# A change to a kernel

A Trainium2 kernel in Tile for eight cores. Each change is traced through the code before it is run; then its result is given, and at the end why.

## The inputs

From the reference program:

~~~python
kernel_name = 'mk_early_fusion_d1_tok_img1024_r4_550f61'
~~~

The reference program's inputs, by name, type and shape, before any split over the cores:

~~~text
x: bfloat16 [16, 3, 256, 256]
txt: bfloat16 [16, 128, 256]
L0_tok_scharr: bfloat16 [2, 1, 3, 3]
L0_attn_qkv_w: bfloat16 [768, 256]
L0_attn_qkv_b: bfloat16 [768]
L0_attn_proj_w: bfloat16 [256, 256]
L0_attn_proj_b: bfloat16 [256]
L0_ffn_gate_w: bfloat16 [8, 256]
L0_ffn_gate_b: bfloat16 [8]
L0_ffn_w1: bfloat16 [8, 256, 352]
L0_ffn_b1: bfloat16 [8, 352]
L0_ffn_w3: bfloat16 [8, 256, 352]
L0_ffn_b3: bfloat16 [8, 352]
L0_ffn_w2: bfloat16 [8, 352, 256]
L0_ffn_b2: bfloat16 [8, 256]
L0_ffn_sw1: bfloat16 [256, 352]
L0_ffn_sb1: bfloat16 [352]
L0_ffn_sw3: bfloat16 [256, 352]
L0_ffn_sb3: bfloat16 [352]
L0_ffn_sw2: bfloat16 [352, 256]
L0_ffn_sb2: bfloat16 [256]
~~~

## The kernel

This version passes the check below.

~~~python
from contextlib import nullcontext
import math
import numpy as np
import ml_dtypes
import concourse.bass as bass
from concourse import mybir
from concourse.replica_groups import get_cc_xor_peer_info
from concourse.dve_ops import TENSOR_TENSOR_REDUCE
BF = mybir.dt.bfloat16
F32 = mybir.dt.float32
FR = mybir.dt.float32r
F16 = mybir.dt.float16
I32 = mybir.dt.int32
U16 = mybir.dt.uint16
U32 = mybir.dt.uint32
AF = mybir.ActivationFunctionType
OP = mybir.AluOpType
AX = mybir.AxisListType
SHARD = ("core_a", "core_b", "hbm")
E, D, H, HEADS = 8, 256, 352, 16
HT = [(0, 128), (128, 128), (224, 128)]
CAP = 384
SUM_RECIP_MIN, SUM_RECIP_MAX = 1e-30, 1e25
ENGINES = (mybir.EngineType.PE, mybir.EngineType.Activation, mybir.EngineType.DVE)
SCHEDULE = """
t0 t1 t0 wa f0 t1 f0 f0 f1 f0 f1 f0 f0 f1 wb f0 f1 f1 f1 f0 f0 f0 f1 f0 f1
f1 f0 f1 f0 f1 f0 f1 e0 e0 f1 e0 f1 e0 e0 e0 e0 e0 e0 e0 e0 e1 e1 e0 e1 e1 e1 e1 e1 e1 e1 e1 e1 e1
"""
PITCH = 392
ROUND16 = 1.5 * 2.0 ** 27
SLOPES = [(2.0 ** -0.5) ** k for k in range(1, 17)]
GRAY = (0.2989, 0.587, 0.114)
def input_shard_spec():
    return {"x": (SHARD, None, None, None), "txt": (SHARD, None, None)}
def _consts():
    bf = ml_dtypes.bfloat16
    p = np.arange(128)
    ident = np.eye(128, dtype=np.float32)
    eu = (p[None, :] == p[:, None] + 1).astype(np.float32)
    el = (p[None, :] == p[:, None] - 1).astype(np.float32)
    par = (p // 16) % 2
    before = (p[:, None] < p[None, :]).astype(np.float32)
    cb = np.concatenate([ident, eu, el, before, np.ones((128, 128))], axis=1).astype(bf)
    ch = np.concatenate([np.tile(p % 16, (128, 1)), np.tile(16 * np.arange(192), (128, 1))], axis=1).astype(np.float16)
    c = np.arange(192)
    rel = (p[:, None] - c[None, :]).astype(np.float32)
    ok = (rel <= 0) & (rel > -64)
    alibi = np.stack([np.where(ok, 4.0 * sl * rel, -1e30) for sl in SLOPES], axis=1).astype(bf)
    masks = np.stack([1.0 - par, par], axis=1).astype(np.float32)
    low = (p[:, None] % 16 == p[None, :] % 16).astype(np.float32)
    high = 1.0 * (p[:, None] // 16 == np.arange(8)[None, :])
    tok = (p[:, None] + 128 * np.arange(3)[None, :])
    base = np.tile(CAP * np.arange(8), (128, 1))
    iota8 = np.tile(np.arange(8), (128, 1))
    cf = np.concatenate([masks, ident, low, high, tok, base, iota8], axis=1).astype(np.float32)
    return cb, cf, ch, alibi.reshape(128, -1)
def kernel(tc, ins, outs):
    nc = tc.nc
    out = outs[0]
    cb_np, cf_np, ch_np, al_np = _consts()
    al_d = nc.inline_tensor(al_np, name="al")
    ch_d = nc.inline_tensor(ch_np, name="ch")
    cb_d = nc.inline_tensor(cb_np, name="cb")
    cf_d = nc.inline_tensor(cf_np, name="cf")
    with (
        tc.sbuf_pool(name="const", bufs=1) as cp,
        tc.sbuf_pool(name="work", bufs=2) as wp,
        tc.psum_pool(name="ps", bufs=6) as pp,
        tc.psum_pool(name="acc", bufs=1) as ap_,
    ):
        def ps(dtype=F32, cols=512):
            return pp.tile([128, cols], dtype, name="ps", tag="ps")
        half = cp.tile([128, 3], F32, name="half")
        nc.gpsimd.memset(half[:], -0.5)
        nc.scalar.preload_act_table_set("natural_log_exp_and_others")
        sc = cp.tile([128, 18], BF, name="sc")
        nc.scalar.dma_start(sc[:], ins["L0_tok_scharr"][:, :, :, :].rearrange("a b c d -> (a b c d)").partition_broadcast(128))
        cb = cp.tile([128, cb_np.shape[1]], BF, name="cbt")
        nc.scalar.dma_start(cb[:], cb_d[:, :])
        tokb = wp.tile([128, 7680], BF, name="tokb", tag="P1", bufs=1)
        xin = tokb[:, 0:3072].rearrange("p (b c n) -> p b c n", b=2, c=3)
        mats = tokb[:, 3072:7680].bitcast(FR).rearrange("p (a b n) -> p a b n", a=3, b=6)
        for b in range(2):
            nc.sync.dma_start(xin[:, b], ins["x"][b].rearrange("c (p t) w -> p c (t w)", t=2))
        cfull = cp.tile([128, cf_np.shape[1]], F32, name="cft")
        nc.scalar.dma_start(cfull[:], cf_d[:, :])
        ch = cp.tile([128, 320], F16, name="cht")
        nc.scalar.dma_start(ch[:], ch_d[:, :])
        txt = cp.tile([128, 2, 256], BF, name="txt")
        nc.sync.dma_start(txt[:], ins["txt"][:, :, :].rearrange("b p d -> p b d"))
        qkvw = cp.tile([128, 6, 256], BF, name="qkvw")
        nc.sync.dma_start(qkvw[:], ins["L0_attn_qkv_w"][:, :].rearrange("(o p) d -> p o d", p=128))
        W = cp.tile([128, HEADS, 192], BF, name="W")
        nc.sync.dma_start(W[:].rearrange("p h n -> p (h n)"), al_d[:, :])
        qkvb = cp.tile([6, 128], BF, name="qkvb")
        nc.sync.dma_start(qkvb[:], ins["L0_attn_qkv_b"][:].rearrange("(o p) -> o p", p=128))
        bvb = cp.tile([128, 256], BF, name="bvb")
        nc.sync.dma_start(bvb[:], ins["L0_attn_qkv_b"][512:768].partition_broadcast(128))
        projw = cp.tile([128, 2, 256], BF, name="projw")
        nc.sync.dma_start(projw[:], ins["L0_attn_proj_w"][:, :].rearrange("(o p) d -> p o d", p=128))
        pbb = cp.tile([128, 256], BF, name="pbb")
        nc.sync.dma_start(pbb[:], ins["L0_attn_proj_b"][:].partition_broadcast(128))
        gatew = cp.tile([8, 256], BF, name="gatew")
        nc.sync.dma_start(gatew[:], ins["L0_ffn_gate_w"][:, :])
        gbb = cp.tile([128, 8], BF, name="gbb")
        nc.sync.dma_start(gbb[:], ins["L0_ffn_gate_b"][:].partition_broadcast(128))
        bias = cp.tile([128, 352], BF, name="bias")
        nc.gpsimd.memset(bias[:], 0.0)
        nc.sync.dma_start(bias[0:8], ins["L0_ffn_b1"][:, :])
        nc.sync.dma_start(bias[8:16], ins["L0_ffn_b3"][:, :])
        nc.sync.dma_start(bias[16:17], ins["L0_ffn_sb1"][:].unsqueeze(0))
        nc.sync.dma_start(bias[17:18], ins["L0_ffn_sb3"][:].unsqueeze(0))
        b2a = cp.tile([9, 256], BF, name="b2a")
        nc.sync.dma_start(b2a[0:8], ins["L0_ffn_b2"][:, :])
        nc.sync.dma_start(b2a[8:9], ins["L0_ffn_sb2"][:].unsqueeze(0))
        w1 = cp.tile([128, 9, 2, 352], BF, name="w1")
        w3 = cp.tile([128, 9, 2, 352], BF, name="w3")
        w2 = cp.tile([128, 9, 3, 256], BF, name="w2")
        nc.sync.dma_start(w1[:, 8], ins["L0_ffn_sw1"][:, :].rearrange("(c p) h -> p c h", p=128))
        nc.sync.dma_start(w3[:, 8], ins["L0_ffn_sw3"][:, :].rearrange("(c p) h -> p c h", p=128))
        nc.sync.dma_start(w2[:, 8, 0:2], ins["L0_ffn_sw2"][0:256, :].rearrange("(c p) d -> p c d", p=128))
        nc.gpsimd.memset(w2[0:32, :, 2], 0.0)
        nc.sync.dma_start(w2[32:128, 8, 2], ins["L0_ffn_sw2"][256:352, :])
        for e0 in range(0, 8, 2):
            nc.sync.dma_start(w1[:, e0:e0 + 2], ins["L0_ffn_w1"][e0:e0 + 2].rearrange("e (c p) h -> p e c h", p=128))
            nc.sync.dma_start(w3[:, e0:e0 + 2], ins["L0_ffn_w3"][e0:e0 + 2].rearrange("e (c p) h -> p e c h", p=128))
            for e in (e0, e0 + 1):
                nc.sync.dma_start(w2[:, e, 0:2], ins["L0_ffn_w2"][e, 0:256].rearrange("(c p) d -> p c d", p=128))
            nc.sync.dma_start(w2[32:128, e0:e0 + 2, 2], ins["L0_ffn_w2"][e0:e0 + 2, 256:352].rearrange("e p d -> p e d"))
        ident, eu, el = cb[:, 0:128], cb[:, 128:256], cb[:, 256:384]
        before, ones = cb[:, 384:512], cb[:, 512:640]
        iota16, iotahi = ch[:, 0:128], ch[:, 128:320]
        cf = cfull[:]
        low, high, tok = cf[:, 130:258], cf[:, 258:266], cf[:, 266:269]
        base8, iota8 = cf[:, 269:277], cf[:, 277:285]
        msk, identf = cf[:, 0:2], cf[:, 2:130]
        s3 = cp.tile([128, 2, 3, 3], BF, name="s3")
        nc.vector.tensor_scalar(s3[:].rearrange("p a b c -> p (a b c)"), sc[:], 0.5, None, OP.mult)
        tmpm = wp.tile([128, 2, 6, 128], F32, name="tmpm", tag="P0", bufs=1)
        def bm(eng, dst, m, i):
            eng.tensor_tensor(
                dst.rearrange("p (a b) m -> p a b m", a=2),
                m.unsqueeze(1).unsqueeze(1).broadcast_to([128, 2, 3, 128]),
                s3[:, :, i, :].unsqueeze(3).broadcast_to([128, 2, 3, 128]),
                OP.mult)
        bm(nc.vector, mats[:, 0], ident, 1)
        bm(nc.vector, mats[:, 1], ident, 2)
        bm(nc.gpsimd, tmpm[:, 0], eu, 0)
        bm(nc.vector, mats[:, 2], ident, 0)
        bm(nc.gpsimd, tmpm[:, 1], el, 2)
        nc.vector.tensor_tensor(mats[:, 1], mats[:, 1], tmpm[:, 0], OP.add)
        nc.vector.tensor_tensor(mats[:, 2], mats[:, 2], tmpm[:, 1], OP.add)
        wT = cp.tile([128, 2, 768], BF, name="wT")
        pT = cp.tile([128, 2, 256], BF, name="pT")
        gT = cp.tile([128, 2, 8], FR, name="gT")
        qb = cp.tile([128, 6], F32, name="qb")
        bT = cp.tile([128, 3, 18], F32, name="bT")
        gray = cp.tile([128, 2, 2, 258], FR, name="gray")
        nc.gpsimd.memset(gray[:, :, :, 0:1].bitcast(F32), 0.0)
        nc.gpsimd.memset(gray[:, :, :, 257:258].bitcast(F32), 0.0)
        hres = cp.tile([128, 2, 3, 256], F32, name="hres")
        def tokenize(b):
            g0 = wp.tile([128, 512], F32, name="g0", bufs=1)
            nc.scalar.mul(g0[:], xin[:, b, 0], GRAY[0])
            g1 = wp.tile([128, 512], F32, name="g1", bufs=1)
            nc.vector.scalar_tensor_tensor(g1[:], xin[:, b, 1], GRAY[1], g0[:], OP.mult, OP.add)
            nc.vector.scalar_tensor_tensor(
                gray[:, b, :, 1:257], xin[:, b, 2].rearrange("p (t w) -> p t w", t=2), GRAY[2],
                g1[:].rearrange("p (t w) -> p t w", t=2), OP.mult, OP.add)
            yield
            for po in range(2):
                cv = ps()
                first = True
                for c in range(2):
                    for pi in range(2):
                        kind = 0 if pi == po else (1 if po == 0 else 2)
                        for dj in range(3):
                            nc.tensor.matmul(cv[:, c * 256:(c + 1) * 256], mats[:, kind, c * 3 + dj],
                                             gray[:, b, pi, dj:dj + 256], start=first,
                                             stop=(pi == 1 and dj == 2), skip_group_check=True)
                            first = False
                nc.vector.tensor_reduce(hres[:, b, po], cv[:].rearrange("p (c w) -> p w c", c=2), AX.X, OP.add,
                                        apply_absolute_value=True)
            nc.gpsimd.tensor_copy(hres[:, b, 2], txt[:, b])
        def layernorm(src, dst, tag):
            st = wp.tile([128, 3, 6], F32, name="st" + tag, tag="st")
            mv = wp.tile([128, 3, 2], F32, name="mv" + tag, tag="mv")
            for t_ in range(3):
                nc.vector.bn_stats(st[:, t_], src[:, t_])
                nc.vector.bn_aggr(mv[:, t_], st[:, t_])
            rs = wp.tile([128, 3], F32, name="rs" + tag, tag="rs")
            nc.gpsimd.tensor_scalar(rs[:], mv[:, :, 1], 1e-5, None, OP.add)
            nc.gpsimd.tensor_tensor(rs[:], rs[:], half[:], OP.pow)
            for t_ in range(3):
                nc.vector.tensor_scalar(dst[:, t_], src[:, t_], mv[:, t_, 0:1], rs[:, t_:t_ + 1], OP.subtract, OP.mult)
        h2 = cp.tile([128, 2, 3, 256], F32, name="h2")
        xn2T = cp.tile([128, 2, 384, 2], BF, name="xn2T")
        rwT = cp.tile([9, 2, 384], BF, name="rwT")
        nc.vector.memset(rwT[:], 1.0)
        rwk = cp.tile([128, 2, 2, 3, 2], F32, name="rwk")
        idxA = cp.tile([128, 2, 192], U16, name="idxA")
        idxB = cp.tile([128, 2, 96], U16, name="idxB")
        cnt = cp.tile([1, 2, 8], I32, name="cnt")
        last_exp = None
        probs = [None, None]
        def front(b):
            nonlocal last_exp
            xn = wp.tile([128, 3, 256], BF, name="xn")
            layernorm(hres[:, b], xn, "a")
            hpb = hres[:, b]
            nc.gpsimd.tensor_tensor(hpb, hres[:, b], pbb[:].unsqueeze(1).broadcast_to([128, 3, 256]), OP.add)
            xnT = wp.tile([128, 2, 384], BF, name="xnT")
            for c in range(2):
                t = ps(BF, 1024)
                for k in range(3):
                    nc.tensor.transpose(t[:, k * 128:(k + 1) * 128], xn[:, k, c * 128:(c + 1) * 128], ident)
                nc.vector.tensor_copy(xnT[:, c, 0:256].rearrange("p (m o) -> p o m", o=2),
                                      t[:, 0:256].rearrange("p (o m) -> p o m", o=2))
                nc.scalar.copy(xnT[:, c, 256:384], t[:, 256:384])
            yield
            qT = wp.tile([128, 2, 384], BF, name="qT")
            kEO = wp.tile([128, 2, 2, 384], BF, name="kEO")
            va = wp.tile([128, 3, 16, 17], BF, name="va")
            for o in range(4):
                t = ps()
                for c in range(2):
                    nc.tensor.matmul(t[:, 0:384], wT[:, c, o * 128:(o + 1) * 128], xnT[:, c], start=(c == 0), stop=(c == 1))
                if o < 2:
                    nc.scalar.activation(qT[:, o], t[:, 0:384], AF.Identity, bias=qb[:, o:o + 1])
                else:
                    for e in range(2):
                        nc.vector.tensor_scalar(kEO[:, e, o - 2], t[:, 0:384], qb[:, o:o + 1], msk[:, e:e + 1], OP.add, OP.mult)
            nc.gpsimd.memset(va[:, :, :, 16:17], 1.0)
            for k in range(3):
                t = ps()
                for c in range(2):
                    nc.tensor.matmul(t[:, 0:256], xnT[:, c, k * 128:(k + 1) * 128], wT[:, c, 512:768], start=(c == 0), stop=(c == 1))
                nc.vector.tensor_tensor(va[:, k, :, 0:16], t[:, 0:256].rearrange("p (h d) -> p h d", h=16),
                                        bvb[:].rearrange("p (h d) -> p h d", h=16), OP.add)
            P = wp.tile([128, 16, 512], BF, name="P", tag="P%d" % b, bufs=1)
            probs[b] = P
            KT = [(0, 0, 192), (128, 192, 192), (256, 384, 128)]
            for e in range(2):
                for ct in range(2):
                    yield
                    ts = [ps() for g in range(4)]
                    for g in range(4):
                        h = ct * 8 + 2 * g + e
                        nc.tensor.matmul(ts[g][:, 0:384].rearrange("p (a n) -> p a n", a=2), ident,
                                         W[:, h].unsqueeze(1).broadcast_to([128, 2, 192]), start=True, stop=False, skip_group_check=True)
                        nc.tensor.matmul(ts[g][:, 384:512], ident, W[:, h, 0:128], start=False, stop=False, skip_group_check=True)
                    for k0, col, n in KT:
                        for g in range(4):
                            r = slice(32 * g, 32 * g + 32)
                            nc.tensor.matmul(ts[g][:, col:col + n], kEO[r, e, ct, k0:k0 + 128], qT[r, ct, k0:k0 + n],
                                             start=False, stop=(col == 384), skip_group_check=True)
                    for g in range(4):
                        h = ct * 8 + 2 * g + e
                        last_exp = nc.scalar.activation(P[:, h], ts[g][:], AF.Exp, scale=0.25)
            yield
            O = wp.tile([128, 6, 128], BF, name="O")
            ov = [ap_.tile([128, 512], F32, name="ov%d" % i, tag=("accA", "accB")[i]) for i in range(2)]
            def head_out(k, h, rows):
                bank = k if k < 2 else h // 8
                col = (h if k < 2 else 16 + h % 8) * 17
                return ov[bank][0:rows, col:col + 17]
            for k in range(3):
                for h in range(16):
                    nc.tensor.matmul(head_out(k, h, 128), P[:, h, KT[k][1]:KT[k][1] + 128], va[:, k, h],
                                     start=(h == 0 and k < 2), stop=(k == 0), skip_group_check=True)
            for k in range(1, 3):
                for h in range(16):
                    c0 = KT[k - 1][1] + 128
                    nc.tensor.matmul(head_out(k, h, 64), P[:, h, c0:c0 + 64], va[:, k - 1, h],
                                     start=False, stop=True, skip_group_check=True)
            rc = wp.tile([128, 2, 24], F32, name="rc")
            for i in range(2):
                o3 = ov[i][:, 0:408].rearrange("p (h d) -> p h d", h=24)
                nc.vector.reciprocal(rc[:, i], o3[:, :, 16])
                nc.vector.tensor_tensor(O[:, 3 * i:3 * i + 3].rearrange("p c (h d) -> p (c h) d", d=16), o3[:, :, 0:16],
                                        rc[:, i].unsqueeze(2).broadcast_to([128, 24, 16]), OP.mult)
            flag = in_range(rc)
            yield
            guard(flag, O, qT, kEO, va)
            yield
            OT = wp.tile([128, 2, 384], BF, name="OT")
            for c in range(2):
                t = ps(BF, 1024)
                for k in range(3):
                    nc.tensor.transpose(t[:, k * 128:(k + 1) * 128], O[:, ((0, 1), (3, 4), (2, 5))[k][c]], ident)
                nc.vector.tensor_copy(OT[:, c], t[:, 0:384])
            for k in range(3):
                t = ps()
                for c in range(2):
                    lt = OT[:, c, 256:384] if k == 2 else OT[:, c, 0:256].rearrange("p (m o) -> p o m", o=2)[:, k]
                    nc.tensor.matmul(t[:, 0:256], lt, pT[:, c], start=(c == 0), stop=(c == 1))
                nc.vector.tensor_tensor(h2[:, b, k], t[:, 0:256], hpb[:, k], OP.add)
            yield
            xn2 = wp.tile([128, 3, 256], F32, name="xn2", bufs=1)
            xn2R = wp.tile([128, 2, 384], FR, name="xn2R", bufs=1)
            layernorm(h2[:, b], xn2, "b")
            yield
            for c in range(2):
                t = ps()
                for k in range(3):
                    nc.tensor.transpose(t[:, k * 128:(k + 1) * 128], xn2[:, k, c * 128:(c + 1) * 128], identf)
                nc.vector.tensor_copy(xn2R[:, c], t[:, 0:384])
                nc.scalar.copy(xn2T[:, b, :, c], t[:, 0:384])
            yield
            t = ps()
            for k in range(3):
                for c in range(2):
                    nc.tensor.matmul(t[:, k * 8:k * 8 + 8], xn2R[:, c, k * 128:(k + 1) * 128], gT[:, c],
                                     start=(k == 0 and c == 0), stop=(c == 1), skip_group_check=True)
            lg = t[:, 0:24].rearrange("p (k e) -> p k e", k=3)
            mx = wp.tile([128, 3], F32, name="mx")
            nc.vector.tensor_reduce(mx[:], lg, AX.X, OP.max)
            sb = wp.tile([128, 3, 8], F32, name="sb")
            nc.vector.tensor_tensor(sb[:], lg, mx[:].unsqueeze(2).broadcast_to([128, 3, 8]), OP.subtract)
            last_exp = nc.scalar.activation(sb[:], sb[:], AF.Exp)
            sm = wp.tile([128, 3], F32, name="sm")
            nc.vector.tensor_reduce(sm[:], sb[:], AX.X, OP.add)
            nc.vector.reciprocal(sm[:], sm[:])
            nc.vector.tensor_tensor(sb[:], sb[:], sm[:].unsqueeze(2).broadcast_to([128, 3, 8]), OP.mult)
            bi = wp.tile([128, 3, 8], F32, name="bi")
            nc.vector.tensor_tensor(bi[:], sb[:], gbb[:].unsqueeze(1).broadcast_to([128, 3, 8]), OP.add)
            m8 = wp.tile([128, 3, 8], F32, name="m8")
            for k in range(3):
                nc.vector.max(m8[:, k], bi[:, k])
            mi = wp.tile([128, 3, 8], U32, name="mi")
            for k in range(3):
                nc.vector.max_index(mi[:, k], m8[:, k], bi[:, k])
            mf = wp.tile([128, 3, 2], F32, name="mf")
            nc.vector.tensor_copy(mf[:], mi[:, :, 0:2])
            oh = wp.tile([128, 2, 3, 8], F32, name="oh")
            nc.vector.tensor_tensor(oh[:], iota8.unsqueeze(1).unsqueeze(1).broadcast_to([128, 2, 3, 8]),
                                    mf[:].rearrange("p t k -> p k t").unsqueeze(3).broadcast_to([128, 2, 3, 8]), OP.is_equal)
            m = wp.tile([128, 3, 8], BF, name="m")
            nc.vector.tensor_tensor(m[:], oh[:, 0], oh[:, 1], OP.add)
            t = ps()
            for k in range(3):
                nc.tensor.matmul(t[:, k * 8:k * 8 + 8], before, m[:, k], start=(k == 0), stop=(k == 0), skip_group_check=True)
                for kk in range(k):
                    nc.tensor.matmul(t[:, k * 8:k * 8 + 8], ones, m[:, kk], start=False, stop=(kk == k - 1), skip_group_check=True)
            for k in range(3):
                nc.tensor.matmul(t[0:1, 24:32], ones[:, 0:1], m[:, k], start=False, stop=(k == 2), skip_group_check=True)
            nc.vector.tensor_scalar(cnt[:, b], t[0:1, 24:32], 1.0, None, OP.max)
            sl8 = wp.tile([128, 3, 8], F32, name="sl8")
            nc.vector.tensor_tensor(sl8[:], t[:, 0:24].rearrange("p (k e) -> p k e", k=3), base8.unsqueeze(1).broadcast_to([128, 3, 8]), OP.add)
            slw = wp.tile([128, 2, 3, 8], F32, name="slw")
            nc.vector.tensor_tensor(slw[:], oh[:], sl8[:].unsqueeze(1).broadcast_to([128, 2, 3, 8]), OP.mult)
            slot = wp.tile([128, 6], F32, name="slot")
            nc.vector.tensor_reduce(slot[:], slw[:].rearrange("p k t e -> p (k t) e"), AX.X, OP.add)
            lo = wp.tile([128, 6], F32, name="lo")
            yield
            hi = wp.tile([128, 6], F32, name="hi")
            nc.vector.tensor_scalar(hi[:], slot[:], -7.5, ROUND16, OP.add, OP.add)
            nc.vector.tensor_scalar(hi[:], hi[:], -ROUND16, None, OP.add)
            nc.vector.tensor_tensor(lo[:], slot[:], hi[:], OP.subtract)
            L = wp.tile([128, 6, 128], F16, name="L", tag="g0", bufs=1)
            R = wp.tile([128, 6, 192], F16, name="R", bufs=1)
            for q in range(6):
                (nc.gpsimd if q > 3 else nc.vector).tensor_scalar(L[:, q], iota16, lo[:, q:q + 1], None, OP.is_equal)
                nc.vector.tensor_scalar(R[:, q], iotahi, hi[:, q:q + 1], tok[:, q % 3:q % 3 + 1], OP.is_equal, OP.mult)
            yield
            t = ps()
            for q in range(6):
                nc.tensor.matmul(t[:, 0:192], L[:, q], R[:, q], start=(q == 0), stop=(q == 5))
            nc.vector.tensor_copy(idxA[:, b], t[:, 0:192])
            sl2 = wp.tile([128, 2, 6], F32, name="sl2")
            nc.vector.scalar_tensor_tensor(sl2[:, 0], slot[:], 4.0 * CAP, slot[:], OP.is_lt, OP.mult)
            nc.vector.tensor_scalar(sl2[:, 1], slot[:], -4.0 * CAP, 0.0, OP.add, OP.max)
            dB = wp.tile([128, 12, 8], F32, name="dB", bufs=1)
            nc.vector.tensor_tensor(dB[:], high.unsqueeze(1).broadcast_to([128, 12, 8]),
                                    sl2[:].rearrange("p a q -> p (a q)").unsqueeze(2).broadcast_to([128, 12, 8]), OP.mult)
            t = ps()
            nc.tensor.matmul(t[:, 0:96], low, dB[:].rearrange("p q n -> p (q n)"), start=True, stop=True)
            nc.scalar.copy(idxB[:, b], t[:, 0:96])
            rwo = wp.tile([128, 2, 3, 8], F32, name="rwo")
            nc.vector.tensor_tensor(rwo[:], oh[:], sb[:].unsqueeze(1).broadcast_to([128, 2, 3, 8]), OP.mult)
            nc.vector.tensor_reduce(rwk[:, b].rearrange("p k t g -> p (k t g)"), rwo[:].rearrange("p k t (g e) -> p (k t g) e", g=2), AX.X, OP.add)
            rw = wp.tile([128, 3, 8], BF, name="rw")
            nc.vector.tensor_tensor(rw[:], rwo[:, 0], rwo[:, 1], OP.add)
            t = ps(BF, 1024)
            for k in range(3):
                nc.tensor.transpose(t[0:8, k * 128:(k + 1) * 128], rw[:, k], ident)
            nc.vector.tensor_copy(rwT[0:8, b], t[0:8, 0:384])
        def in_range(rc):
            r = rc[:].rearrange("p a h -> p (a h)")
            ge = wp.tile([128, 48], F32, name="ge")
            nc.vector.tensor_scalar(ge[:], r, SUM_RECIP_MIN, None, OP.is_ge)
            ok = wp.tile([128, 48], BF, name="ok")
            nc.vector.scalar_tensor_tensor(ok[:], r, SUM_RECIP_MAX, ge[:], OP.is_le, OP.mult)
            t = ps()
            nc.tensor.matmul(t[0:1, 0:48], ones[:, 0:1], ok[:], start=True, stop=True)
            flag = wp.tile([1, 1], I32, name="flag")
            with nc.allow_low_precision("counts up to 6144 are exact"):
                nc.vector.tensor_reduce(flag[:], t[0:1, 0:48], AX.X, OP.add)
            return flag
        def guard(flag, O, qT, kEO, va):
            good = nc.values_load(flag[0:1, 0:1], min_val=0, max_val=48 * 128)
            with tc.If(good < 48 * 128):
                with tc.For_i(0, 2) as ct, tc.For_i(0, 8) as hm:
                    h = ct * 8 + hm
                    Wh = W[:, bass.ds(h, 1)].rearrange("p a n -> p (a n)")
                    qh = wp.tile([128, 384], BF, name="qh", bufs=1)
                    kf = wp.tile([128, 384], BF, name="kf", bufs=1)
                    nc.vector.tensor_scalar(qh[:], qT[:, bass.ds(ct, 1)].rearrange("p a n -> p (a n)"), high[:, bass.ds(hm, 1)], None, OP.mult)
                    nc.vector.tensor_tensor(kf[:], kEO[:, 0, bass.ds(ct, 1)].rearrange("p a n -> p (a n)"),
                                            kEO[:, 1, bass.ds(ct, 1)].rearrange("p a n -> p (a n)"), OP.add)
                    for k in range(3):
                        sc_ = ps()
                        lo_ = 128 if k == 0 else 0
                        nc.tensor.matmul(sc_[:, 128:256], Wh[:, 0:128], ident, start=True, stop=False, skip_group_check=True)
                        nc.tensor.matmul(sc_[:, 128:256], qh[:, k * 128:(k + 1) * 128], kf[:, k * 128:(k + 1) * 128],
                                         start=False, stop=True, skip_group_check=True)
                        st = wp.tile([128, 256], F32, name="st_", bufs=1)
                        if k > 0:
                            nc.tensor.matmul(sc_[0:64, 0:128], Wh[:, 128:192], ident, start=False, stop=False, skip_group_check=True)
                            nc.tensor.matmul(sc_[0:64, 0:128], qh[:, k * 128:k * 128 + 64], kf[:, (k - 1) * 128:k * 128],
                                             start=False, stop=True, skip_group_check=True)
                            nc.vector.memset(st[:, 0:128], -1e30)
                            nc.vector.tensor_copy(st[0:64, 0:128], sc_[0:64, 0:128])
                        nc.vector.tensor_copy(st[:, 128:256], sc_[:, 128:256])
                        mm = wp.tile([128, 2], F32, name="mm")
                        nc.vector.tensor_reduce(mm[:, 0:1], st[:, lo_:256], AX.X, OP.max)
                        nc.vector.tensor_scalar(mm[:, 0:1], mm[:, 0:1], -0.25, None, OP.mult)
                        pq = wp.tile([128, 2, 256], BF, name="pq", bufs=1)
                        nc.scalar.activation(pq[:, 0, lo_:256], st[:, lo_:256], AF.Exp, bias=mm[:, 0:1], scale=0.25)
                        tp = ps(BF, 1024)
                        for i in range(lo_ // 128, 2):
                            nc.tensor.transpose(tp[:, i * 128:(i + 1) * 128], pq[:, 0, i * 128:(i + 1) * 128], ident)
                        nc.vector.tensor_copy(pq[:, 1, lo_:256], tp[:, lo_:256])
                        ov = ps()
                        for i in range(lo_ // 128, 2):
                            nc.tensor.matmul(ov[:, 0:17], pq[:, 1, i * 128:(i + 1) * 128],
                                             va[:, k - 1 + i, bass.ds(h, 1)].rearrange("p a n -> p (a n)"),
                                             start=(i == lo_ // 128), stop=(i == 1))
                        nc.vector.reciprocal(mm[:, 1:2], ov[:, 16:17])
                        blk = ct * 3 + 2 if k == 2 else ct + 3 * k
                        nc.vector.tensor_scalar(O[:, bass.ds(blk, 1), bass.ds(hm * 16, 16)].rearrange("p a n -> p (a n)"),
                                                ov[:, 0:16], mm[:, 1:2], None, OP.mult)
        def weights_a():
            for c in range(2):
                t = ps(BF, 1024)
                for o in range(6):
                    nc.tensor.transpose(t[:, o * 128:(o + 1) * 128], qkvw[:, o, c * 128:(c + 1) * 128], ident)
                nc.scalar.copy(wT[:, c], t[:, 0:768])
            t = ps(BF, 1024)
            nc.tensor.transpose(t[:, 16:22], qkvb[:, :], ident[0:6, 0:6])
            nc.vector.tensor_copy(qb[:], t[:, 16:22])
        def weights_b():
            t = ps(BF, 1024)
            for c in range(2):
                for o in range(2):
                    nc.tensor.transpose(t[:, c * 256 + o * 128:c * 256 + (o + 1) * 128], projw[:, o, c * 128:(c + 1) * 128], ident)
            nc.scalar.copy(pT[:].rearrange("p c o -> p (c o)"), t[:, 0:512])
            t = ps(BF, 1024)
            for c in range(2):
                nc.tensor.transpose(t[:, c * 8:(c + 1) * 8], gatew[:, c * 128:(c + 1) * 128], ident[0:8, 0:8])
            for j, (o, n) in enumerate(HT):
                nc.tensor.transpose(t[0:n, 32 + 18 * j:50 + 18 * j], bias[0:18, o:o + n], ident[0:18, 0:18])
            nc.vector.tensor_copy(gT[:].rearrange("p c e -> p (c e)"), t[:, 0:16])
            nc.vector.tensor_copy(bT[:].rearrange("p c e -> p (c e)"), t[:, 32:86])
        def once(f):
            f()
            yield
        wa, wb = once(weights_a), once(weights_b)
        def step(g, n=1):
            for _ in range(n):
                next(g, None)
        every = cp.tile([128, 8, 2, 768], BF, name="every")
        mine = cp.tile([128, 2, 768], BF, name="mine")
        outv = out[:, :, :].rearrange("(r b) n d -> b r n d", b=2)
        def send(cc, b, sem):
            total = sum(bin(get_cc_xor_peer_info(q, q).peer_dma_mask).count("1") for q in range(8))
            for arm in tc.SwitchCoreId([mybir.EngineType.Pool, mybir.EngineType.SP], n=128):
                r = arm.logical % 8
                peer = get_cc_xor_peer_info(arm.logical, r)
                cc.remote_dma(every[:, r, b], mine[:, b], remote_sem=cc.sems[sem], pid=peer.peer_pid,
                              routing_id=peer.peer_routing_id, dma_engine_mask=peer.peer_dma_mask)
                if r == 0:
                    cc.wait_inc(cc.sems[sem], total, acquire=[every[:, :, b]])
                    nc.sync.dma_start(outv[b][:, 0:256].rearrange("r (p t) d -> p r (t d)", t=2), every[:, :, b, 0:512])
                    nc.sync.dma_start(outv[b][:, 256:384].rearrange("r p d -> p r d"), every[:, :, b, 512:768])
        first_silu = True
        with tc.collective(replica_groups=[list(range(8))], shared_outs=[every[:]], sems=2) as cc:
            regs = {}
            for eng, nm in ((nc.tensor, "pe"), (nc.scalar, "act"), (nc.vector, "dve")):
                regs[nm] = [eng.alloc_register("cnt_%s%d" % (nm, i)) for i in range(8)]
            def ffn(b):
                nonlocal first_silu
                accA = ap_.tile([128, 512], F32, name="accA", tag="accA")
                accB = ap_.tile([128, 512], F32, name="accB", tag="accB")
                acc = [accA[:, 0:256], accA[:, 256:512], accB[:, 0:256]]
                for k in range(3):
                    nc.tensor.matmul(acc[k], rwT[:, b, k * 128:(k + 1) * 128], b2a[:], start=(k != 1), stop=False, skip_group_check=True)
                us = []
                for j, (o, n) in enumerate(HT):
                    A1, A3 = ps(), ps()
                    for A, w in ((A3, w3), (A1, w1)):
                        for c in range(2):
                            nc.tensor.matmul(A[:, 0:384], w[:, 8, c, o:o + n], xn2T[:, b, :, c], start=(c == 0), stop=(c == 1))
                    u = wp.tile([128, 384], BF, name="us", bufs=3)
                    nc.scalar.activation(u[:], A3[:, 0:384], AF.Identity, bias=bT[:, j, 17:18])
                    nc.vector.scalar_tensor_tensor(u[:], A1[:, 0:384], bT[:, j, 16:17], u[:], OP.add, OP.mult)
                    us.append(u)
                yield
                for j, u in enumerate(us):
                    si = nc.scalar.activation(u[:], u[:], AF.Silu)
                    if first_silu:
                        first_silu = False
                        tc.add_manual_dep(si.ins, last_exp.ins.name, mybir.DependencyInfo(mybir.DependencyClass.NoSync, mybir.DependencyReason.DATA), reason="table order")
                    for k in range(3):
                        nc.tensor.matmul(acc[k], u[:, k * 128:(k + 1) * 128], w2[:, 8, j], start=False, stop=(j == 2), skip_group_check=True)
                for k in range(3):
                    nc.vector.tensor_tensor(h2[:, b, k], acc[k], h2[:, b, k], OP.add)
                yield
                shp = {}
                for eng, nm, pats in ((nc.tensor, "pe", (0, 1, 2)), (nc.scalar, "act", (1, 2, 3)), (nc.vector, "dve", (1, 2))):
                    rg = regs[nm]
                    eng.reg_load(rg, cnt[0:1, b])
                    vals = [eng.snap(r, min_val=1, max_val=CAP) for r in rg]
                    for pi, pat in enumerate(pats):
                        sh = [eng.shape_register(8 * pi + i) for i in range(8)]
                        for i in (0, 4):
                            eng.move_shape(sh[i:i + 4], [[(PITCH, 3), (1, v)] if pat == 3 else [(pat, v)] for v in vals[i:i + 4]])
                        shp[nm, pat] = sh
                oeT = probs[b][:].rearrange("p h n -> p (h n)")[:, 0:8 * CAP * 2].rearrange("p (e n c) -> p e n c", e=8, c=2)
                def up(e):
                    xg = wp.tile([128, CAP, 2], BF, name="xg", bufs=5)
                    nc.gpsimd.indirect_copy(xg[:].rearrange("p n c -> p (n c)").bitcast(F32), xn2T[:, b].rearrange("p n c -> p (n c)").bitcast(F32), idxA[:, b, e * 24:(e + 1) * 24], True)
                    pe0, pe1, pe2 = (shp["pe", i][e] for i in range(3))
                    ac1, ac2, ac3 = shp["act", 1][e], shp["act", 2][e], shp["act", 3][e]
                    dv1 = shp["dve", 1][e]
                    u1 = wp.tile([128, 3, PITCH], BF, name="u1", bufs=2)
                    u3 = wp.tile([128, 3, PITCH], BF, name="u3", bufs=2)
                    for j, (o, n) in enumerate(HT):
                        A1, A3 = ps(), ps()
                        for A, w, r in ((A3, w3, 8 + e), (A1, w1, e)):
                            nc.tensor.matmul(A[:, 0:CAP].shape_from_register(pe1), bias[:, o:o + n],
                                             ident[:, r:r + 1].broadcast_to([128, CAP]).shape_from_register(pe0), start=True, stop=False)
                            for c in range(2):
                                nc.tensor.matmul(A[:, 0:CAP].shape_from_register(pe1), w[:, e, c, o:o + n],
                                                 xg[:, :, c].shape_from_register(pe2), start=False, stop=(c == 1))
                        nc.scalar.activation(u3[:, j, 0:CAP].shape_from_register(ac1), A3[:, 0:CAP].shape_from_register(ac1), AF.Copy)
                        nc.vector.custom_op(TENSOR_TENSOR_REDUCE, out=u3[:, j, 0:CAP].shape_from_register(dv1), in0=A1[:, 0:CAP].shape_from_register(dv1),
                                            in1=u3[:, j, 0:CAP].shape_from_register(dv1), s1=1.0)
                    nc.scalar.activation(u1[:, :, 0:CAP].shape_from_register(ac3), u3[:, :, 0:CAP].shape_from_register(ac3), AF.Silu)
                    return u1
                def down(e, u1):
                    pe1 = shp["pe", 1][e]
                    ac1, ac2 = shp["act", 1][e], shp["act", 2][e]
                    dv1, dv2 = shp["dve", 1][e], shp["dve", 2][e]
                    for c in range(2):
                        Dn = ap_.tile([128, 512], F32, name="Dn", tag=("accA", "accB")[c])
                        for j in range(3):
                            nc.tensor.matmul(Dn[:, 0:CAP].shape_from_register(pe1), w2[:, e, j, c * 128:(c + 1) * 128],
                                             u1[:, j, 0:CAP].shape_from_register(pe1), start=(j == 0), stop=(j == 2))
                        if c == 0:
                            nc.scalar.activation(oeT[:, e, :, c].shape_from_register(ac2), Dn[:, 0:CAP].shape_from_register(ac1), AF.Copy)
                        else:
                            nc.vector.tensor_copy(oeT[:, e, :, c].shape_from_register(dv2), Dn[:, 0:CAP].shape_from_register(dv1))
                def combine(half):
                    cg = wp.tile([128, 2, 384, 2], BF, name="cg", tag="xn")
                    nc.gpsimd.indirect_copy(cg[:].rearrange("p q n c -> p (q n c)").bitcast(F32),
                                            oeT[:, 4 * half:4 * half + 4].rearrange("p e n c -> p (e n c)").bitcast(F32),
                                            idxB[:, b, 48 * half:48 * half + 48], True)
                    for q in range(2):
                        t = ps(BF, 1024)
                        for k in range(3):
                            for c in range(2):
                                nc.tensor.transpose(t[:, k * 256 + c * 128:k * 256 + (c + 1) * 128], cg[:, q, k * 128:(k + 1) * 128, c], ident)
                        for k in range(3):
                            dst = mine[:, b, k * 256:(k + 1) * 256] if half and q else h2[:, b, k]
                            nc.vector.scalar_tensor_tensor(dst, t[:, k * 256:(k + 1) * 256], rwk[:, b, q, k, half:half + 1], h2[:, b, k], OP.mult, OP.add)
                prev = None
                for e in range(8):
                    cur = up(e)
                    if prev is not None:
                        down(e - 1, prev)
                    if e == 6:
                        combine(0)
                    prev = cur
                    yield
                down(7, prev)
                yield
                combine(1)
                send(cc, b, b)
            t0, t1, f0, f1, e0, e1 = tokenize(0), tokenize(1), front(0), front(1), ffn(0), ffn(1)
            for g in SCHEDULE.split():
                with tc.high_priority() if g[2:] else nullcontext():
                    step({"t0": t0, "t1": t1, "f0": f0, "f1": f1, "e0": e0, "e1": e1, "wa": wa, "wb": wb}[g[:2]])
~~~

## The check

Each version is built for the chip and then run in the instruction-level simulator with its race detector on. The run must end, and the outputs must be finite and agree with the reference within bounds. A version can fail by a data race, a semaphore race, a deadlock, NaN or inf, wrong values, a read of memory that it has not written, or a refusal by the build. The simulator fills memory that was never written with NaN and refuses most reads of bytes that still belong to an earlier tile. Tile gives a tile its slot at its first write; tiles of one tag take their slots in the order in which the code first writes them, while other ready work may be reordered; a deadlock over slots is found when the kernel is built.

## Change 1, to the kernel above

~~~diff
--- before.py
+++ after.py
@@ -23,8 +23,8 @@
 SUM_RECIP_MIN, SUM_RECIP_MAX = 1e-30, 1e25
 ENGINES = (mybir.EngineType.PE, mybir.EngineType.Activation, mybir.EngineType.DVE)
 SCHEDULE = """
-t0 t1 t0 wa f0 t1 f0 f0 f1 f0 f1 f0 f0 f1 wb f0 f1 f1 f1 f0 f0 f0 f1 f0 f1
-f1 f0 f1 f0 f1 f0 f1 e0 e0 f1 e0 f1 e0 e0 e0 e0 e0 e0 e0 e0 e1 e1 e0 e1 e1 e1 e1 e1 e1 e1 e1 e1 e1
+t0 t1 t0 wa f0 t1 f0 f0 f1 f0 f1 f0 f0 f1 wb f0 f1 f0 f0 f0 f1 f0 f0 f1 f0 f1 f1 f1 f0 f1 f0
+e0 f1! e0 e0 f1! f1! e0 e0 e0 f1! e0 f1! e0 e0 e0 e0 e1 e0 e1 e0 e1 e1 e1 e1 e0 e1 e1 e1 e1 e1 e1 e1 e1
 """
 PITCH = 392
 ROUND16 = 1.5 * 2.0 ** 27
@@ -279,6 +279,7 @@
                 nc.vector.reciprocal(rc[:, i], o3[:, :, 16])
                 nc.vector.tensor_tensor(O[:, 3 * i:3 * i + 3].rearrange("p c (h d) -> p (c h) d", d=16), o3[:, :, 0:16],
                                         rc[:, i].unsqueeze(2).broadcast_to([128, 24, 16]), OP.mult)
+            yield
             flag = in_range(rc)
             yield
             guard(flag, O, qT, kEO, va)
@@ -304,8 +305,11 @@
                 t = ps()
                 for k in range(3):
                     nc.tensor.transpose(t[:, k * 128:(k + 1) * 128], xn2[:, k, c * 128:(c + 1) * 128], identf)
-                nc.vector.tensor_copy(xn2R[:, c], t[:, 0:384])
-                nc.scalar.copy(xn2T[:, b, :, c], t[:, 0:384])
+                if c == 0:
+                    nc.vector.tensor_copy(xn2R[:, c], t[:, 0:384])
+                else:
+                    nc.scalar.copy(xn2R[:, c], t[:, 0:384])
+                nc.scalar.copy(xn2T[:, b, :, c], xn2R[:, c].bitcast(F32))
             yield
             t = ps()
             for k in range(3):
@@ -483,20 +487,17 @@
                     cc.wait_inc(cc.sems[sem], total, acquire=[every[:, :, b]])
                     nc.sync.dma_start(outv[b][:, 0:256].rearrange("r (p t) d -> p r (t d)", t=2), every[:, :, b, 0:512])
                     nc.sync.dma_start(outv[b][:, 256:384].rearrange("r p d -> p r d"), every[:, :, b, 512:768])
-        first_silu = True
+        first_silu = 0
         with tc.collective(replica_groups=[list(range(8))], shared_outs=[every[:]], sems=2) as cc:
             regs = {}
             for eng, nm in ((nc.tensor, "pe"), (nc.scalar, "act"), (nc.vector, "dve")):
                 regs[nm] = [eng.alloc_register("cnt_%s%d" % (nm, i)) for i in range(8)]
             def ffn(b):
                 nonlocal first_silu
-                accA = ap_.tile([128, 512], F32, name="accA", tag="accA")
-                accB = ap_.tile([128, 512], F32, name="accB", tag="accB")
-                acc = [accA[:, 0:256], accA[:, 256:512], accB[:, 0:256]]
-                for k in range(3):
-                    nc.tensor.matmul(acc[k], rwT[:, b, k * 128:(k + 1) * 128], b2a[:], start=(k != 1), stop=False, skip_group_check=True)
                 us = []
                 for j, (o, n) in enumerate(HT):
+                    if j > 0:
+                        yield
                     A1, A3 = ps(), ps()
                     for A, w in ((A3, w3), (A1, w1)):
                         for c in range(2):
@@ -506,11 +507,17 @@
                     nc.vector.scalar_tensor_tensor(u[:], A1[:, 0:384], bT[:, j, 16:17], u[:], OP.add, OP.mult)
                     us.append(u)
                 yield
+                for u in us:
+                    si = nc.scalar.activation(u[:], u[:], AF.Silu)
+                    if first_silu < 3:
+                        first_silu += 1
+                        tc.add_manual_dep(si.ins, last_exp.ins.name, mybir.DependencyInfo(mybir.DependencyClass.NoSync, mybir.DependencyReason.DATA), reason="table order")
+                accA = ap_.tile([128, 512], F32, name="accA", tag="accA")
+                accB = ap_.tile([128, 512], F32, name="accB", tag="accB")
+                acc = [accA[:, 0:256], accA[:, 256:512], accB[:, 0:256]]
+                for k in range(3):
+                    nc.tensor.matmul(acc[k], rwT[:, b, k * 128:(k + 1) * 128], b2a[:], start=(k != 1), stop=False, skip_group_check=True)
                 for j, u in enumerate(us):
-                    si = nc.scalar.activation(u[:], u[:], AF.Silu)
-                    if first_silu:
-                        first_silu = False
-                        tc.add_manual_dep(si.ins, last_exp.ins.name, mybir.DependencyInfo(mybir.DependencyClass.NoSync, mybir.DependencyReason.DATA), reason="table order")
                     for k in range(3):
                         nc.tensor.matmul(acc[k], u[:, k * 128:(k + 1) * 128], w2[:, 8, j], start=False, stop=(j == 2), skip_group_check=True)
                 for k in range(3):
~~~

### Trace

1. The diff by hunk.
   - `SCHEDULE` is rewritten, and some `f1` steps carry `!`.
   - `front` gains a `yield` before `in_range(rc)`.
   - `xn2R` for c=1 is now written by ScalarE, and `xn2T` is copied from `xn2R[:, c].bitcast(F32)` instead of PSUM.
   - `first_silu` becomes a counter.
   - `ffn` yields between the three `j` trips. The three Silu calls are gathered, and `accA`/`accB` with the `rwT` matmuls move behind them.

2. Segment counts. `front` yields once after `xnT`, four times in the score loop, once after it, then at the new place, after the flag, the guard, `h2`, the layernorm, `xn2T`, `lo`, and L/R. That is 14 yields and 15 segments. `f0` occurs 15 times, ten in the schedule up to `f0 f0 f0` and five after. `f1` occurs ten times on the first line and five on the second, so 15. `ffn` yields 2 + 1 + 1 + 8 + 1 = 13 times, so 14 segments. `e0` occurs 1+2+3+1+4+1+1+1 = 14 times and `e1` 1+1+4+8 = 14. Every generator runs to its end, `send` included.

3. Producers before readers in the new order. The second line begins `e0 f1! e0 e0 f1! f1! e0 e0 e0 f1! e0 f1!`. All of `f0` is done by then, so e0(1) reads `xn2T[:, 0]` from f0(12), and e0(4) reads `rwT[:, 0]` from f0(15). `wb` comes before f0(7), while `pT` is first read in f0(10), `gT` in f0(13) and `bT` in e0(1). For batch 1, f1(15) stands before e0(8), and e1(1) stands after e0(11). `idxA`, `cnt`, `rwT` and `rwk` of batch 1 are all written before use.

4. Does the Silu dependency point at something traced later? f1(13) holds the router's `last_exp = nc.scalar.activation(sb[:], sb[:], AF.Exp)`, and e0(4) follows it directly. The three Silus of batch 0 point at that Exp. The Exp needs f1(12) and ps slots, and nothing of e0(4). No cycle arises, and `first_silu < 3` skips batch 1. As an integer under `nonlocal` it is sound Python.

5. accA/accB, one slot each. The first writes in code order are f0(7), f1(7), e0(4), then Dn of e0(6) to e0(13), then e1(4), then Dn of batch 1. In e0(4) the acc tiles are filled and evacuated by `nc.vector.tensor_tensor(h2[:, b, k], acc[k], ...)` within the segment. e1(4) comes after e0(13), which holds `down(7, prev)`. No acc tile stays open across a step that requests the same tag, so no slot cycle forms.

6. The accumulation flags after the move. k=0 starts in accA columns 0-255 and clears the bank's bits. k=1 has start=False on columns 256-511, where the bits are clear, so it overwrites. k=2 starts accB. The Trainium skill's PSUM page states that `first_mm` clears the whole bank and that a later group without it overwrites clear bits. The shared-expert matmuls then accumulate, which is right.

7. Single-buffered tags. `xn2` is written in f0(11), last read in f0(12), and next written in f1(11). `xn2R` is written in f0(12), last read in f0(13), and next written in f1(12). `L` and `R` are used in f0(14) and f0(15), before f1(14). `us` has three slots; e0(1) to e0(3) fill them, e0(4) drains them, and e1(1) is the next writer. `rc` and `O` have two slots for two fronts. The ps tiles are all requested and consumed inside one segment, with at most four open together.

8. High priority. The loop already had `tc.high_priority() if g[2:] else nullcontext()`, now used for the first time. Could f1(12) take a ps slot ahead of e0(3) and block it? Tiles of one tag keep their code order of first write, so f1(12) only waits for earlier ones, which depend on nothing of f1(12).

9. The new ScalarE copies. `nc.scalar.copy(xn2R[:, c], t[:, 0:384])` reads PSUM and writes SBUF with a four-byte type. ScalarE has both ports. The rows written are c=1, and DVE writes c=0, so both halves of `xn2R` exist before the router matmuls. The tile keeps the FR dtype, so the matmul sees the same declared type. The page does not speak of ScalarE producing float32r; nothing printed forbids it.

10. `xn2T` from `xn2R[:, c].bitcast(F32)`. The bitcast keeps four bytes and the 384 count, and the bytes were written just before, by DVE for c=0 or ACT for c=1. For c=1 it is a read after write on one engine, which Tile orders by semaphore through the tile. Any rounding to float32r is finer than the bf16 rounding that follows, so the values hardly move. PSUM bank `t` now has one reader per c, so two engines reading the bank disappears as a concern.

11. Shape registers. `eng.shape_register(8 * pi + i)` has the same numbers for both batches. e1(5) runs `reg_load` and `move_shape`, and now stands before e0(14). Does e0 still need the old shapes? The uses are in `up` and `down`; the last is `down(7, prev)` in e0(13), before e1(5). e0(14) is `combine(1)` and `send`, with fixed shapes. The overwrite follows every old reader in each engine's code order.

12. The new shapes now live across the switch in `send(cc, 0, 0)`. The switch names Pool and SP only, while the registers sit on PE, ACT and DVE and no line in the switch moves them. `u1` of up(1) also crosses to e1(7), held in one of two slots while up(2) takes the other.

13. Batch data at e1(5)/e1(6) before e0(14). `oeT` is `probs[b]`, separate tiles P0 and P1. `mine[:, b]`, `every[:, :, b]` and `cc.sems[b]` are split by batch. `cg` takes the two-slot tag "xn": cg0 from e0(11) is read there, and cg1 in e0(14). No overlap results.

14. The guard. f0(8) makes the flag, f0(9) reads it, and f0(10) reads O. f1(9) follows f1(8) in the same way. The delayed flag lengthens the lives of `rc` and `O`, which have slots.

15. Weighing. No order, slot, flag or bank fault appears. The riskiest new access is the batch 1 shape-register load before e0(14), closed by `down(7, prev)` standing in e0(13). Next is the float32r write on ScalarE, closed by the tile's FR type and the full write of both halves. The forecast is a pass, with a small residue on the builder's treatment of those two.

Verdict before the run: it passes the check (chance of passing: 84 in 100).

### Result

The version passed the check.

## Why change 1 passed

A near version read memory that it had not written, or went out of bounds:

~~~text
concourse.bass_interp.WorkerFailure: Worker process crashed during simulation: 4 (exit code 1), 6 (exit code 1)
Worker 4 raised RuntimeError: Attempt to read data for sbuf tensor u1_1737 (id: 169) accessed memory that's potentially conflicting with
- u1_1513 (line 537, id: 150)
(The other workers' errors are in this exception's `raised`, and on stderr.)
~~~

From that version to this one (the hunks that bear on the fault; 2 others are left out):

~~~diff
--- before.py
+++ after.py
@@ -24,6 +24,6 @@
 ENGINES = (mybir.EngineType.PE, mybir.EngineType.Activation, mybir.EngineType.DVE)
 SCHEDULE = """
-t0 t1 t0 wa f0 t1 f0 f0 f1 f0 f1 f0 f0 f1 wb f0 f1 f0 f0 f0 f1 f0 f0 f1 f0 f1! f1! f1! f0 f1! f0 f1!
-e0 f1! e0 e0 f1! e0 f1! e0 f1! e0 e0 e0 e1 e1 e1 e0 e1 e0 e0 e1 e0 e1 e1 e1 e1 e1 e1 e1
+t0 t1 t0 wa f0 t1 f0 f0 f1 f0 f1 f0 f0 f1 wb f0 f1 f0 f0 f0 f1 f0 f0 f1 f0 f1 f1 f1 f0 f1 f0
+e0 f1! e0 e0 f1! f1! e0 e0 e0 f1! e0 f1! e0 e0 e0 e0 e1 e0 e1 e0 e1 e1 e1 e1 e0 e1 e1 e1 e1 e1 e1 e1 e1
 """
 PITCH = 392
@@ -492,11 +495,8 @@
             def ffn(b):
                 nonlocal first_silu
-                accA = ap_.tile([128, 512], F32, name="accA", tag="accA")
-                accB = ap_.tile([128, 512], F32, name="accB", tag="accB")
-                acc = [accA[:, 0:256], accA[:, 256:512], accB[:, 0:256]]
-                for k in range(3):
-                    nc.tensor.matmul(acc[k], rwT[:, b, k * 128:(k + 1) * 128], b2a[:], start=(k != 1), stop=False, skip_group_check=True)
                 us = []
                 for j, (o, n) in enumerate(HT):
+                    if j > 0:
+                        yield
                     A1, A3 = ps(), ps()
                     for A, w in ((A3, w3), (A1, w1)):
~~~

The riskiest point is the shape registers. Both batches use the same ones: `regs[nm]` is allocated once, and `eng.shape_register(8 * pi + i)` gives both batches the same numbers. Keeping a `shp` per `ffn` call therefore does not preserve batch 0's counts once batch 1 runs `reg_load` and `move_shape`. The code's rule is that batch 0's last shaped access must precede that reload.

Here the reload is in e1(5). Batch 0's last shaped use is `down(7, prev)` in e0(13), which the schedule places before e1(3). What remains, e0(14), is `combine(1)` and `send`, with fixed shapes.

The near version's `ffn` had 12 segments, and the reload was in e1(3). Its schedule put e1(3) between e0(8) and e0(9). So `up(5)` wrote `u1` over batch 0's count for expert 5, and `down(5)` in e0(9) read it over batch 1's. Where batch 1's count is larger, the read runs into columns this tile never wrote, still belonging to an earlier tile of the slot. The message says this of `u1_1737` and `u1_1513`: likely `up(5)` and `up(1)` of batch 0. The 224 between the two numbers fits the tiles and instructions that the code writes from `up(1)` to `up(5)`, while `up(3)` to `up(5)` gives only 90. `u1` has two slots, so `up(1)`, `up(3)` and `up(5)` share one, and an `up(3)` with a smaller count leaves the last columns of `up(1)` in place. Later experts were written and read under the same shapes. Only workers 4 and 6 are named, which fits counts that depend on the data.

On a chip. No chip run of this version is shown, and a pass in the simulator leaves that open.

The trace in hindsight. The forecast was right. Step 11 decided it: it names the shared register numbers, the reload in e1(5) and the last use in e0(13), and the near version's message bears this out. The recounts hold: 15 `front` segments and 14 of `ffn`. The pass settles for the simulator and build the doubts of steps 9 and 10, the ScalarE write to `xn2R` and the bitcast read. Step 9 rested on nothing printed forbidding that write. Step 11's order on each engine rests on Tile keeping `move_shape` behind its earlier readers, which no printed line shows.

To carry over. When a schedule change interleaves two generators that reload the same numbered shape registers, count segments and check that one generator's last shaped read comes before the other's reload, because separate Python dictionaries do not separate the registers.
